# A change to a kernel

A Trainium2 kernel in raw Bass. Each change is traced through the code before it is run; then its result is given, and at the end why.

## The inputs

From the reference program:

~~~python
kernel_name = 'mk_gnn_preln_d1_gnn_r64_7d6331'
~~~

The reference program's inputs, by name, type and shape:

~~~text
x: float32 [100000, 128]
src: int32 [25000]
dst: int32 [25000]
edge_attr_20: float32 [25000, 20]
edge_weight: float32 [25000]
L0_gnn_W_in2f: float32 [128, 128]
L0_gnn_W_f1: float32 [20, 128]
L0_gnn_b_f1: float32 [128]
L0_gnn_W_f2: float32 [128, 128]
L0_gnn_b_f2: float32 [128]
L0_gnn_W_o1: float32 [128, 128]
L0_gnn_b_o1: float32 [128]
L0_gnn_W_o2: float32 [128, 128]
L0_gnn_b_o2: float32 [128]
~~~

## The kernel

This version passes the check below. Lines that stand in the diff are not repeated here, as marked.

~~~python
import math
from contextlib import ExitStack
import concourse.bass as bass
from concourse import mybir
F32 = mybir.dt.float32
BF16 = mybir.dt.bfloat16
I32 = mybir.dt.int32
ALU = mybir.AluOpType
ACT = mybir.ActivationFunctionType
P = 128
NODES = 100000
EDGES = 25000
D = 128
RBF = 20
LN_EPS = 1e-5
LN2 = math.log(2.0)
EXP_CAP = 2.0**60
RSQRT_MAGIC = float(0x5F3759DF)
NEWTON = 3
TPC = 4
CHUNK = TPC * P
CHUNKS = -(-EDGES // CHUNK)
TILES = CHUNKS * TPC
GROUP = 7
GROUPS = CHUNKS // GROUP
GT = GROUP * TPC
TAIL = EDGES - (CHUNKS - 1) * CHUNK
ZROWS = 2048
ZBLOCKS = -(-NODES // ZROWS)
DUMP = ZBLOCKS * ZROWS
CLEAR_GROUPS = 1 + (ZBLOCKS - GROUP) // (2 * GROUP)
assert GROUP + 2 * GROUP * (CLEAR_GROUPS - 1) == ZBLOCKS
ROWS = 1024
RPP = ROWS // P
BLOCK = RPP * D
BLOCKS = -(-NODES // ROWS)
HALVES = 2 * BLOCKS
SLOTS = 7
LAG = 2
BGROUP = SLOTS
BGROUPS = BLOCKS // BGROUP
HGROUP = 2 * BGROUP
assert CHUNKS == GROUP * GROUPS and BLOCKS == BGROUP * BGROUPS and ROWS == 2 * TPC * P
def gnn_layer(nc, x, src, dst, edge_attr, edge_weight, w_in2f, w_f1, b_f1, w_f2, b_f2, w_o1, b_o1, w_o2, b_o2, out):
    agg = nc.dram_tensor("agg", (DUMP + CHUNK, D), F32, kind="Internal").ap()
    src_padded = nc.dram_tensor("src_padded", (CHUNKS, CHUNK), I32, kind="Internal").ap()
    with ExitStack() as ctx:
        def sb(name, shape, dt=F32):
            return ctx.enter_context(nc.sbuf_tensor(name, shape, dt))
        def ps(name):
            return ctx.enter_context(nc.psum_tensor(name, [P, CHUNK], F32))
        def sem(name):
            return ctx.enter_context(nc.semaphore(name))
        rows_io = sb("rows_io", [P, TILES * D])
        agg_in_sb = rows_io[:, 0 : SLOTS * BLOCK].rearrange("p (k f) -> p k f", k=SLOTS)
        x_sb = sb("x_sb", [P, SLOTS, BLOCK])
        feats = sb("feats", [P, CHUNKS, TPC * RBF])
        src_all = sb("src_all", [P, GROUP, CHUNK], I32)
        dst_idx = sb("dst_idx", [P, TILES], I32)
        agg_idx = sb("agg_idx", [P, TILES], I32)
# ... lines 61 to 71 stand in the diff
        ln_b = sb("ln_b", [P, GT])
        rsq = sb("rsq", [P, GT])
        h = sb("h", [P, CHUNK])
        hT = sb("hT", [P, CHUNK])
        g = sb("g", [P, CHUNK])
        feat_in = sb("feat_in", [P, TPC * RBF])
        featT = sb("featT", [TPC * RBF, P])
        soft1 = sb("soft1", [P, CHUNK])
        act1 = sb("act1", [P, CHUNK])
        msg = sb("msg", [P, CHUNK])
        pairs = [sb(f"pairs{j}", [P, CHUNK - j * P]) for j in range(TPC)]
# ... lines 83 to 89 stand in the diff
        w2 = sb("w2", [P, D])
        wo1 = sb("wo1", [P, D])
        wo2 = sb("wo2", [P, D])
        half = sb("half", [P, 1])
        b1 = sb("b1", [P, 1])
# ... lines 95 to 116 stand in the diff
        s_src = sem("s_src")
        s_pad = sem("s_pad")
        s_wts = sem("s_wts")
        s_par = sem("s_par")
        s_bias = sem("s_bias")
        s_feat = sem("s_feat")
        s_zero = sem("s_zero")
        s_ident = sem("s_ident")
        s_iota = sem("s_iota")
        s_prep = sem("s_prep")
# ... lines 127 to 133 stand in the diff
        stored = [sem(f"stored{k}") for k in range(SLOTS)]
        bn_done = sem("bn_done")
        ln_step = sem("ln_step")
        h_done = sem("h_done")
        hT_ps = sem("hT_ps")
        hT_sb = sem("hT_sb")
        g_ps = sem("g_ps")
        g_sb = sem("g_sb")
        feat_sb = sem("feat_sb")
        fT_ps = sem("fT_ps")
        fT_sb = sem("fT_sb")
        a1_ps = sem("a1_ps")
        exp1 = sem("exp1")
        cap1 = sem("cap1")
        log1 = sem("log1")
# ... lines 149 to 155 stand in the diff
        aggT_ps = sem("aggT_ps")
        aggT_sb = sem("aggT_sb")
        z2_ps = sem("z2_ps")
        exp2 = sem("exp2")
        cap2 = sem("cap2")
        log2 = sem("log2")
# ... lines 162 to 167 stand in the diff
        def block_rows(ap, m):
            at = min(m * ROWS, NODES - ROWS) if isinstance(m, int) else m * ROWS
            return ap[bass.ds(at, ROWS), :].rearrange("(p r) d -> p (r d)", p=P)
        full = CHUNKS - 1
        full_edges = full * CHUNK
        @block.sync
        def _(sp):
            def load_rows(tile, v, s):
                sp.dma_start(tile[0:full, :], v[0:full_edges].rearrange("(n i) -> n i", i=CHUNK)).then_inc(s, 16)
                sp.dma_start(tile[full:CHUNKS, 0:TAIL], v[full_edges:EDGES].rearrange("(n i) -> n i", n=1)).then_inc(s, 16)
            sp.wait_ge(s_init, 1)
            load_rows(dst_rows, dst, s_dst)
            sp.wait_ge(s_init, 2)
            load_rows(src_rows, src, s_src)
            sp.wait_ge(s_init, 3)
# ... lines 183 to 189 stand in the diff
            sp.wait_ge(s_init, 5)
            for i in range(TPC):
                sp.dma_start(w1_at[i * RBF : (i + 1) * RBF, i, :], w_f1[:, :]).then_inc(s_par, 16)
# ... lines 193 to 199 stand in the diff
                sp.dma_start(src_all[:, c, :], src_padded[bass.ds(n, 1), :].to_broadcast([P, CHUNK])).then_inc(src_in[c], 16)
            for c in range(GROUP):
                load_src(c, c)
            sp.wait_ge(s_init, 6)
            def clear(zb):
                sp.dma_start(agg[bass.ds(zb * ZROWS, ZROWS), :].rearrange("(p r) d -> p (r d)", p=P), zeros).then_inc(s_zero, 16)
            dump = agg[DUMP : DUMP + CHUNK, :].rearrange("(p r) d -> p (r d)", p=P)
            sp.dma_start(dump, x_sb[:, 0, 0:CHUNK]).then_inc(s_zero, 16)
            for zb in range(GROUP):
                clear(zb)
# ... lines 210 to 216 stand in the diff
            with sp.Fori(1, CLEAR_GROUPS) as group:
                next_src(group, 2)
            with sp.Fori(CLEAR_GROUPS, GROUPS) as group:
                next_src(group, 0)
            def load_x(m, k):
                sp.dma_start(x_sb[:, k, :], block_rows(x, m)).then_inc(x_in[k], 16)
# ... lines 223 to 229 stand in the diff
            for m in range(SLOTS - LAG):
                load_agg(m, m)
            def turn(group, first=False, last=False):
                for k in range(BGROUP):
                    m = group * BGROUP + k
                    sp.wait_ge(added, 2 * m + 2)
                    if last and k == BGROUP - 1:
                        sp.wait_ge(stored[k - 1], 16 * BGROUPS)
                    sp.dma_start(block_rows(out, m), x_sb[:, k, :]).then_inc(stored[k], 16)
                    back = k - LAG
                    if back >= 0:
                        sp.wait_ge(stored[back], group * 16 + 16)
                    elif not first:
                        sp.wait_ge(stored[back % BGROUP], group * 16)
                    if not (last and back >= 0):
                        load_x(m + SLOTS - LAG, back % BGROUP)
                        load_agg(m + SLOTS - LAG, back % BGROUP)
            turn(0, first=True)
            with sp.Fori(1, BGROUPS - 1) as group:
                turn(group)
            turn(BGROUPS - 1, last=True)
            for k in range(BGROUP - LAG, BGROUP):
                sp.wait_ge(stored[k], 16 * BGROUPS)
# ... lines 253 to 262 stand in the diff
            for t in range(TILES):
                chunk = t // TPC
                c = chunk % GROUP
                if t % TPC == 0 and chunk >= GROUP:
                    gp.wait_ge(gathered[c], 16 * TPC * (chunk // GROUP))
                gp.indirect_dma_start(
                    rows_io[:, t * D : (t + 1) * D], None, x[:, :], bass.IndirectOffsetOnAxis(dst_idx[:, t : t + 1], 0)
                ).then_inc(gathered[c], 16)
            gp.wait_ge(s_zero, 16 * (ZBLOCKS + 1))
            for t in range(TILES):
# ... lines 273 to 285 stand in the diff
                act.activation(feat_in[:, :], feats[:, bass.ds(n, 1), :].rearrange("q n k -> q (n k)"), ACT.Copy).then_inc(feat_sb, 1)
            def evac_featT(n):
                act.wait_ge(fT_ps, n + 1)
                act.activation(featT[:, :], ps_fT, ACT.Copy).then_inc(fT_sb, 1)
            def exp_1(n):
                act.wait_ge(a1_ps, n + 1)
                act.activation(soft1[:, :], ps_a1[:, :], ACT.Exp, bias=b1[:, :]).then_inc(exp1, 1)
            def log_1(n):
                act.wait_ge(cap1, n + 1)
                act.activation(soft1[:, :], soft1[:, :], ACT.Ln, bias=half[:, :], scale=0.5).then_inc(log1, 1)
            def evac_hT(n):
                act.wait_ge(hT_ps, n + 1)
                act.activation(hT[:, :], ps_hT[:, :], ACT.Copy).then_inc(hT_sb, 1)
            def evac_g(n, first=False):
                if not first:
# ... lines 301 to 310 stand in the diff
                    copy_feats(n + 2)
                if ahead >= 1:
                    exp_1(n + 1)
            act.preload_act_table_set("natural_log_exp_and_others")
            act.wait_ge(s_feat, 32)
            act.wait_ge(s_init, 7)
            act.wait_ge(s_bias, 64)
            copy_feats(0)
            evac_featT(0)
            copy_feats(1)
            exp_1(0)
            step(0, first=True)
            with act.Fori(1, CHUNKS - 2) as n:
# ... lines 324 to 329 stand in the diff
                    act.activation(soft2[u % 2][:, :], soft2[u % 2][:, :], ACT.Ln, bias=half[:, :], scale=0.5).then_inc(log2, 1)
                if out_of & 1:
                    act.wait_ge(aggT_ps, b + 1)
                    act.activation(aggT[u % 2][:, :], ps_aggT[u % 2][:, :], ACT.Copy).then_inc(aggT_sb, 1)
                if out_of & 2:
                    act.wait_ge(z2_ps, b)
                    k = (u - 1) % 2
                    act.activation(soft2[k][:, :], ps_z2[k][:, :], ACT.Exp, bias=bo1[:, :]).then_inc(exp2, 1)
            for u in range(HGROUP):
                half_block(u, u, (1, 3)[u] if u < 2 else 7)
            with act.Fori(1, BGROUPS) as group:
                for u in range(HGROUP):
                    half_block(group * HGROUP + u, u, 7)
            half_block(HALVES, 0, 6)
            half_block(HALVES + 1, 1, 4)
        @block.tensor
        def _(pe):
            def transpose_feats(n):
                pe.wait_ge(feat_sb, n + 1)
                pe.transpose(ps_fT, feat_in[:, :], ident[:, :]).then_inc(fT_ps, 1)
            def filter_1(n, first=False):
                if not first:
                    pe.wait_ge(act1_sb, n)
                pe.wait_ge(fT_sb, n + 1)
# ... lines 354 to 371 stand in the diff
                    tr = pe.transpose(ps_hT[:, j * P : (j + 1) * P], h[:, j * P : (j + 1) * P], ident[:, :])
                tr.then_inc(hT_ps, 1)
            def in2f(n, first=False):
# ... lines 375 to 391 stand in the diff
                transpose_h(n)
                in2f(n, first)
# ... lines 394 to 402 stand in the diff
                else:
                    pe.wait_ge(s_wts, 32)
                for j in range(TPC):
# ... lines 406 to 412 stand in the diff
            step(0, first=True)
            step(1, second=True)
            with pe.Fori(2, CHUNKS - 1) as n:
                step(n)
            step(CHUNKS - 1, ahead=False)
            sum_pairs(CHUNKS - 1)
            def half_block(b, u, group, parts=7, early=False):
                if parts & 1:
                    k = u // 2
                    if u % 2 == 0:
                        pe.wait_ge(agg_in[k], group * 16 + 16)
                    for j in range(TPC):
                        at = (u % 2 * TPC + j) * D
                        tr = pe.transpose(ps_aggT[u % 2][:, j * P : (j + 1) * P], agg_in_sb[:, k, at : at + D], ident[:, :])
                    tr.then_inc(aggT_ps, 1)
                if parts & 4:
                    k = (u - 3) % 2
# ... lines 430 to 436 stand in the diff
                    pe.matmul(ps_z2[k][:, :], wo1[:, :], aggT[k][:, :], start=True, stop=True).then_inc(z2_ps, 1)
            pe.wait_ge(msgs_ready, CHUNKS)
            for u in range(HGROUP):
                half_block(u, u, 0, 1 if u < 1 else 3 if u < 3 else 7, early=u < 5)
            with pe.Fori(1, BGROUPS) as group:
                for u in range(HGROUP):
                    half_block(group * HGROUP + u, u, group)
            half_block(HALVES, 0, None, 6)
            half_block(HALVES + 1, 1, None, 4)
            half_block(HALVES + 2, 2, None, 4)
        @block.vector
        def _(dve):
            dve.memset(dst_rows, 0).then_inc(s_init, 1)
            dve.memset(src_rows, DUMP + CHUNK - 1).then_inc(s_init, 1)
            dve.memset(weight_rows[:, :], 0.0).then_inc(s_init, 1)
            dve.memset(w1_at[:, :, :], 0.0).then_inc(s_init, 1)
            dve.memset(feats[:, full, :], 0.0).then_inc(s_init, 1)
            dve.memset(zeros, 0.0).then_inc(s_init, 1)
            dve.memset(half[:, :], 0.5).then_inc(s_init, 1)
            mine = 0
            def own(instruction):
                nonlocal mine
                mine += 1
                instruction.then_inc(s_mine, 1)
                dve.wait_ge(s_mine, mine)
            def columns(table, bank):
                return dve.tensor_copy(table.rearrange("p (n j) -> p n j", j=TPC), bank[:, 0:TILES].rearrange("p (j n) -> p n j", j=TPC))
            dve.wait_ge(s_dst, 32)
            dve.tensor_copy(dst_rows_f[0:CHUNKS, :], dst_rows[0:CHUNKS, :]).then_inc(s_prep, 1)
# ... lines 466 to 497 stand in the diff
                for j in range(TPC):
                    bn = dve.bn_stats(stats[:, c * TPC + j, :], rows_io[:, tile_cols(n * TPC + j)])
                bn.then_inc(bn_done, 1)
            LN_STEPS = 12 + 3 * NEWTON
            def finish_stats(group):
                k = 0
                def then(instruction):
                    nonlocal k
                    k += 1
                    instruction.then_inc(ln_step, 1)
                    dve.wait_ge(ln_step, group * LN_STEPS + k)
                mean0, mean1, m20, m21 = (stats[:, :, i] for i in (1, 4, 2, 5))
                dve.wait_ge(bn_done, (group + 1) * GROUP)
                then(dve.tensor_tensor(mean[:, :], mean0, mean1, ALU.add))
                then(dve.tensor_tensor(ln_a[:, :], mean0, mean1, ALU.subtract))
                then(dve.tensor_tensor(var[:, :], m20, m21, ALU.add))
                then(dve.tensor_scalar(mean[:, :], mean[:, :], 0.5, None, ALU.mult))
                then(dve.scalar_tensor_tensor(ln_a[:, :], ln_a[:, :], 0.25, ln_a[:, :], ALU.mult, ALU.mult))
                then(dve.tensor_scalar(var[:, :], var[:, :], 1.0 / D, LN_EPS, ALU.mult, ALU.add))
                then(dve.tensor_tensor(var[:, :], var[:, :], ln_a[:, :], ALU.add))
                then(dve.tensor_single_scalar(ln_b[:, :].bitcast(I32), var[:, :].bitcast(I32), 1, ALU.logical_shift_right))
                then(dve.tensor_scalar(rsq[:, :].bitcast(I32), ln_b[:, :].bitcast(I32), -1.0, RSQRT_MAGIC, ALU.mult, ALU.add))
                for _ in range(NEWTON):
                    then(dve.tensor_tensor(ln_a[:, :], rsq[:, :], rsq[:, :], ALU.mult))
# ... lines 522 to 547 stand in the diff
                for j in range(TPC):
                    k, cols = c * TPC + j, slice(j * D, (j + 1) * D)
                    op = dve.scalar_tensor_tensor(msg[:, cols], ps_w[:, cols], scale[:, k : k + 1], g[:, cols], ALU.mult, ALU.mult)
                op.then_inc(msg_sb, 1)
            def centre(n, c):
                for j in range(TPC):
# ... lines 554 to 581 stand in the diff
            for c in range(GROUP):
                step(c, c, 0, first=c == 0)
            finish_stats(1)
            with dve.Fori(1, GROUPS - 1) as group:
                for c in range(GROUP):
                    step(group * GROUP + c, c, group)
# ... lines 588 to 594 stand in the diff
                        dve.wait_ge(o_ps, b - 3)
                    dve.wait_ge(log2, b - 1)
                    k = u % 2
                    dve.scalar_tensor_tensor(act2[k][:, :], ps_z2[k][:, :], bo1_ln2[:, :], soft2[k][:, :], ALU.add, ALU.max).then_inc(act2_sb, 1)
                if parts & 2:
                    dve.wait_ge(exp2, b)
                    k = (u - 1) % 2
                    dve.tensor_scalar(soft2[k][:, :], soft2[k][:, :], EXP_CAP, None, ALU.min).then_inc(cap2, 1)
# ... lines 603 to 609 stand in the diff
            for u in range(1, HGROUP):
                half_block(u, u, 0, 2 if u < 2 else 3 if u < 3 else 7, early=u < 4)
            with dve.Fori(1, BGROUPS) as group:
                for u in range(HGROUP):
                    half_block(group * HGROUP + u, u, group)
            half_block(HALVES, 0, BGROUPS)
            half_block(HALVES + 1, 1, BGROUPS, 5)
            half_block(HALVES + 2, 2, BGROUPS, 4)
_INS = [
    "x", "src", "dst", "edge_attr_20", "edge_weight", "L0_gnn_W_in2f", "L0_gnn_W_f1", "L0_gnn_b_f1",
    "L0_gnn_W_f2", "L0_gnn_b_f2", "L0_gnn_W_o1", "L0_gnn_b_o1", "L0_gnn_W_o2", "L0_gnn_b_o2",
]
def kernel(**inputs):
    import numpy as _np
    import concourse.bacc as _bacc
    from concourse import mybir as _mybir
    from concourse.bass_utils import run_bass_kernel_spmd as _run
    nc = _bacc.Bacc("TRN2", target_bir_lowering=False, num_devices=1)
    arrays, args = {}, []
    for name in _INS:
        a = _np.ascontiguousarray(inputs[name])
        arrays[f"in_{name}_dram"] = a
        args.append(nc.dram_tensor(f"in_{name}_dram", a.shape, _mybir.dt.from_np(a.dtype), kind="ExternalInput").ap())
    args.append(nc.dram_tensor("out_0_dram", (NODES, D), F32, kind="ExternalOutput").ap())
    gnn_layer(nc, *args)
    r = _run(nc, [arrays], core_ids=[0])
    return r.results[0]["out_0_dram"]
~~~

## The check

Each version is built for the chip and then run in the instruction-level simulator with its race detector on. The run must end, and the outputs must be finite and agree with the reference within bounds. A version can fail by a data race, a semaphore race, a deadlock, NaN or inf, wrong values, a read of memory that it has not written, or a refusal by the build. The simulator fills memory that was never written with NaN and refuses most reads of bytes that still belong to an earlier tile.

## Change 1, to the kernel above

~~~diff
--- before.py
+++ after.py
@@ -61,11 +61,16 @@
         src_cols = sb("src_cols", [P, 2, TILES])
         weight = sb("weight", [P, TILES])
         dump_row = sb("dump_row", [P, TPC])
+        dump_row_1 = sb("dump_row_1", [P, TPC])
         stats = sb("stats", [P, GT, 6])
         mean = sb("mean", [P, GT])
         per_edge = sb("per_edge", [P, 3, TPC + GT])
-        scale, src_now, src_less_dump = (per_edge[:, i, :] for i in range(3))
-        later = sb("later", [P, TPC])
+        src_now, src_less_dump, scale = (per_edge[:, i, :] for i in range(3))
+        count = sb("count", [P, TPC])
+        again = sb("again", [P, TPC])
+        last = sb("last", [P, 2, TPC])
+        last_before = sb("last_before", [P, 2, TPC])
+        last_bf = sb("last_bf", [P, TPC], BF16)
         picked = sb("picked", [P, TPC])
         var = sb("var", [P, GT])
         ln_a = sb("ln_a", [P, GT])
@@ -83,7 +88,9 @@
         aggT = [sb(f"aggT{k}", [P, CHUNK]) for k in range(2)]
         soft2 = [sb(f"soft2{k}", [P, CHUNK]) for k in range(2)]
         act2 = [sb(f"act2{k}", [P, CHUNK]) for k in range(2)]
+        onward = [None, aggT[0][:, 0:P], aggT[0][:, P : 3 * P], aggT[1][:, 0 : 3 * P]]
         ident = sb("ident", [P, P])
+        ident_bf = sb("ident_bf", [P, P], BF16)
         ones_bf = sb("ones_bf", [P, P], BF16)
         w_in = sb("w_in", [P, D])
         w1_at = sb("w1_at", [TPC * RBF, TPC, D])
@@ -95,22 +102,24 @@
         bo1 = sb("bo1", [P, 1])
         b1_ln2 = sb("b1_ln2", [P, 1])
         bo1_ln2 = sb("bo1_ln2", [P, 1])
-        bias_rows = [sb(f"bias_rows{k}", [P, D]) for k in range(2)]
-        bias_bf = [sb(f"bias_bf{i}", [P, D], BF16) for i in range(3)]
-        bias_parts = [sb(f"bias_parts{k}", [P, D], BF16) for k in range(2)]
+        b2_rows = sb("b2_rows", [P, D])
+        bo2_rows = sb("bo2_rows", [P, D])
+        b2_bf = [sb(f"b2_bf{i}", [P, D], BF16) for i in range(3)]
+        b2_parts = sb("b2_parts", [P, TPC, D], BF16)
         dst_rows = hT[:, :].bitcast(I32)
         dst_rows_f = g
         src_rows = act1[:, :].bitcast(I32)
         src_rows_f = soft1
         weight_rows = msg
         zeros = x_sb[:, 0:2, :]
-        later_mask = x_sb[:, 2, 0:CHUNK]
+        pair_mask = x_sb[:, 2, 0:CHUNK]
         dump_i = x_sb[:, 3, 0:TPC].bitcast(I32)
-        bank = [ps(f"bank{k}") for k in range(7)]
+        bank = [ps(f"bank{k}") for k in range(6)]
         ps_mask = ps("ps_mask")
-        ps_hT, ps_g, ps_a1, ps_w, ps_sum = bank[0:5]
+        ps_hT, ps_g, ps_a1, ps_w, ps_sum, ps_last = bank
         ps_fT = ps_hT[0 : TPC * RBF, 0:P]
         ps_aggT, ps_z2, ps_o = bank[0:2], bank[2:4], bank[4:6]
+        seen = sem("seen")
         s_mine = sem("s_mine")
         s_init = sem("s_init")
         s_dst = sem("s_dst")
@@ -127,7 +136,7 @@
         s_pprep = sem("s_pprep")
         agg_done = sem("agg_done")
         gathered = [sem(f"gathered{c}") for c in range(GROUP)]
-        scattered = sem("scattered")
+        scattered = [sem(f"scattered{j}") for j in range(TPC)]
         src_in = [sem(f"src_in{c}") for c in range(GROUP)]
         x_in = [sem(f"x_in{k}") for k in range(SLOTS)]
         agg_in = [sem(f"agg_in{k}") for k in range(SLOTS)]
@@ -149,7 +158,12 @@
         act1_sb = sem("act1_sb")
         w_ps = sem("w_ps")
         pairs_sb = sem("pairs_sb")
+        last_sb = sem("last_sb")
+        last_ps = sem("last_ps")
+        onward_sb = sem("onward_sb")
         picked_sb = sem("picked_sb")
+        chosen = sem("chosen")
+        rows_set = sem("rows_set")
         msg_sb = sem("msg_sb")
         sum_ps = sem("sum_ps")
         msgs_ready = sem("msgs_ready")
@@ -162,6 +176,7 @@
         act2_sb = sem("act2_sb")
         o_ps = sem("o_ps")
         added = sem("added")
+        biased = sem("biased")
         block = ctx.enter_context(nc.Block())
         def tile_cols(t):
             return bass.ds(t * D, D)
@@ -183,7 +198,7 @@
             load_rows(weight_rows, edge_weight, s_wts)
             for tile, v in ((b1, b_f1), (bo1, b_o1)):
                 sp.dma_start(tile[:, :], v.rearrange("(p a) -> p a", a=1)).then_inc(s_bias, 16)
-            for tile, v in zip(bias_rows, (b_f2, b_o2)):
+            for tile, v in ((b2_rows, b_f2), (bo2_rows, b_o2)):
                 sp.dma_start(tile[:, :], v.rearrange("(a d) -> a d", a=1).to_broadcast([P, D])).then_inc(s_bias, 16)
             for tile, v in ((w_in, w_in2f), (w2, w_f2), (wo1, w_o1), (wo2, w_o2)):
                 sp.dma_start(tile[:, :], v[:, :]).then_inc(s_par, 16)
@@ -193,7 +208,7 @@
             by_quad = edge_attr[0:full_edges, :].rearrange("(n q i) k -> q n (i k)", q=P, i=TPC)
             sp.dma_start(feats[:, 0:full, :], by_quad).then_inc(s_feat, 16)
             sp.dma_start(feats[0 : TAIL // TPC, full, :], edge_attr[full_edges:EDGES, :].rearrange("(q i) k -> q (i k)", i=TPC)).then_inc(s_feat, 16)
-            sp.wait_ge(s_src, 32)
+            sp.wait_ge(s_prep, 4)
             sp.dma_start(src_padded[:, :], src_rows[0:CHUNKS, :]).then_inc(s_pad, 16)
             sp.wait_ge(s_pad, 16)
             def load_src(n, c):
@@ -210,7 +225,7 @@
             def next_src(group, clears):
                 for c in range(GROUP):
                     n = group * GROUP + c
-                    sp.wait_ge(pairs_sb, n - GROUP + 1)
+                    sp.wait_ge(onward_sb, n - GROUP + 1)
                     load_src(n, c)
                     for i in range(clears):
                         clear(n * clears - GROUP * (clears - 1) + i)
@@ -223,7 +238,7 @@
             def load_agg(m, k):
                 sp.dma_start(agg_in_sb[:, k, :], block_rows(agg, m)).then_inc(agg_in[k], 16)
             sp.wait_ge(s_zero, 16 * (ZBLOCKS + 1))
-            sp.wait_ge(s_prep, 5)
+            sp.wait_ge(s_prep, 6)
             for m in range(SLOTS - LAG):
                 load_x(m, m)
             sp.wait_ge(agg_done, 1)
@@ -253,10 +268,12 @@
         @block.gpsimd
         def _(gp):
             gp.memset(ident[:, :], 0.0).then_inc(s_ident, 1)
-            gp.memset(later_mask, 0.0).then_inc(s_ident, 1)
-            gp.wait_ge(s_ident, 2)
+            gp.memset(pair_mask, 0.0).then_inc(s_ident, 1)
+            gp.memset(ident_bf[:, :], 0.0).then_inc(s_ident, 1)
+            gp.wait_ge(s_ident, 3)
+            gp.affine_select(out=ident_bf[:, :], in_=ident_bf[:, :], compare_op=ALU.not_equal, fill=1.0, base=0, pattern=[[-1, P]], channel_multiplier=1).then_inc(s_ident, 1)
             gp.affine_select(out=ident[:, :], in_=ident[:, :], compare_op=ALU.not_equal, fill=1.0, base=0, pattern=[[-1, P]], channel_multiplier=1).then_inc(s_ident, 1)
-            gp.affine_select(out=later_mask, in_=later_mask, compare_op=ALU.is_ge, fill=1.0, base=0, pattern=[[-1, CHUNK]], channel_multiplier=1).then_inc(s_ident, 1)
+            gp.affine_select(out=pair_mask, in_=pair_mask, compare_op=ALU.is_ge, fill=1.0, base=-1, pattern=[[-1, CHUNK]], channel_multiplier=1).then_inc(s_ident, 1)
             gp.iota(dump_i, pattern=[[P, TPC]], base=DUMP, channel_multiplier=1).then_inc(s_iota, 1)
             gp.memset(ones_bf[:, :], 1.0).then_inc(s_iota, 1)
             gp.wait_ge(s_prep, 2)
@@ -273,13 +290,20 @@
                 chunk, j = divmod(t, TPC)
                 if j == 0:
                     gp.wait_ge(msgs_ready, chunk + 1)
-                    if chunk:
-                        gp.wait_ge(scattered, 16 * TPC * chunk)
+                    gp.wait_ge(rows_set, chunk + 1)
+                if chunk:
+                    gp.wait_ge(scattered[j], 16 * chunk)
                 gp.indirect_dma_start(
                     agg[:, :], bass.IndirectOffsetOnAxis(agg_idx[:, t : t + 1], 0), rows_io[:, t * D : (t + 1) * D], None, compute_op=ALU.add
-                ).then_inc(scattered, 16)
-            gp.wait_ge(scattered, 16 * TILES)
+                ).then_inc(scattered[j], 16)
+            for j in range(TPC):
+                gp.wait_ge(scattered[j], 16 * CHUNKS)
             gp.sem_inc(agg_done, 1)
+            with gp.Fori(0, BGROUPS) as group:
+                for k in range(BGROUP):
+                    gp.wait_ge(x_in[k], group * 16 + 16)
+                    rows = x_sb[:, k, :].rearrange("p (r d) -> p r d", d=D)
+                    gp.tensor_tensor(rows, rows, bo2_rows[:, :].rearrange("p (a d) -> p a d", a=1).to_broadcast([P, RPP, D]), ALU.add).then_inc(biased, 1)
         @block.scalar
         def _(act):
             def copy_feats(n):
@@ -301,10 +325,16 @@
                     act.wait_ge(msg_sb, n)
                 act.wait_ge(g_ps, n + 1)
                 act.activation(g[:, :], ps_g[:, :], ACT.Copy).then_inc(g_sb, 1)
+            def evac_sum(n):
+                act.wait_ge(sum_ps, n + 1)
+                act.sem_inc(seen, 1)
+                act.activation(rows_io[:, bass.ds(n * CHUNK, CHUNK)], ps_sum[:, :], ACT.Copy).then_inc(msgs_ready, 1)
             def step(n, first=False, ahead=2):
                 evac_hT(n)
                 log_1(n)
                 evac_g(n, first)
+                if not first:
+                    evac_sum(n - 1)
                 if ahead >= 1:
                     evac_featT(n + 1)
                 if ahead >= 2:
@@ -324,6 +354,7 @@
                 step(n)
             step(CHUNKS - 2, ahead=1)
             step(CHUNKS - 1, ahead=0)
+            evac_sum(CHUNKS - 1)
             def half_block(b, u, out_of=3):
                 if out_of & 4:
                     act.wait_ge(cap2, b - 1)
@@ -354,18 +385,18 @@
                 for i in range(TPC):
                     mm = pe.matmul(ps_a1[:, i::TPC], w1_at[:, i, :], featT[:, :], start=True, stop=True)
                 mm.then_inc(a1_ps, 1)
-            def rows_product(bank, lhs, w, parts):
+            def rows_product(bank, lhs, w, parts=None):
+                if parts is not None:
+                    pe.matmul(bank[:, :], ones_bf[:, :], parts, start=True, stop=True)
                 for j in range(TPC):
                     tile = bank[:, j * D : (j + 1) * D]
-                    if parts is not None:
-                        pe.matmul(tile, ones_bf[:, :], parts[:, :], start=True, stop=False)
-                    mm = pe.matmul(tile, lhs[:, j * P : (j + 1) * P], w[:, :], start=parts is None, stop=True)
+                    mm = pe.matmul(tile, lhs[:, j * P : (j + 1) * P], w[:, :], start=parts is None, stop=True, skip_group_check=parts is not None)
                 return mm
             def filter_2(n, first=False):
                 if not first:
                     pe.wait_ge(msg_sb, n)
                 pe.wait_ge(act1_sb, n + 1)
-                rows_product(ps_w, act1, w2, bias_parts[0]).then_inc(w_ps, 1)
+                rows_product(ps_w, act1, w2, b2_parts[:, :, :].rearrange("p j d -> p (j d)")).then_inc(w_ps, 1)
             def transpose_h(n):
                 pe.wait_ge(h_done, n + 1)
                 for j in range(TPC):
@@ -375,17 +406,25 @@
                 if not first:
                     pe.wait_ge(g_sb, n)
                 pe.wait_ge(hT_sb, n + 1)
-                rows_product(ps_g, hT, w_in, None).then_inc(g_ps, 1)
+                rows_product(ps_g, hT, w_in).then_inc(g_ps, 1)
             def sum_pairs(n, first=False):
                 if not first:
                     pe.wait_ge(msgs_ready, n)
+                    pe.wait_ge(onward_sb, n)
                 pe.wait_ge(pairs_sb, n + 1)
                 pe.wait_ge(msg_sb, n + 1)
                 for to in range(TPC):
-                    for j in range(to + 1):
-                        at = (to - j) * P
-                        mm = pe.matmul(ps_sum[:, to * D : (to + 1) * D], pairs[j][:, at : at + P], msg[:, j * D : (j + 1) * D], start=j == 0, stop=j == to)
+                    terms = [(pairs[j][:, (to - j) * P : (to - j + 1) * P], msg[:, j * D : (j + 1) * D]) for j in range(to + 1)]
+                    if not first:
+                        terms += [(onward[i][:, to * P : (to + 1) * P], rows_io[:, bass.ds((n - 1) * CHUNK + i * D, D)]) for i in range(to + 1, TPC)]
+                    for q, (lhs, rhs) in enumerate(terms):
+                        mm = pe.matmul(ps_sum[:, to * D : (to + 1) * D], lhs, rhs, start=q == 0, stop=q == len(terms) - 1)
                 mm.then_inc(sum_ps, 1)
+            def spread_last(n):
+                pe.wait_ge(last_sb, n + 1)
+                for j in range(TPC - 1):
+                    mm = pe.matmul(ps_last[:, j * P : (j + 1) * P], last_bf[:, j : j + 1].to_broadcast([P, P]), ident_bf[:, :], start=True, stop=True)
+                mm.then_inc(last_ps, 1)
             def step(n, first=False, second=False, ahead=True):
                 if not first:
                     sum_pairs(n - 1, first=second)
@@ -394,9 +433,11 @@
                 if ahead:
                     transpose_feats(n + 1)
                 filter_2(n, first)
+                if not first:
+                    spread_last(n)
                 if ahead:
                     filter_1(n + 1)
-            pe.wait_ge(s_ident, 4)
+            pe.wait_ge(s_ident, 6)
             for k, rows in enumerate((dst_rows_f, src_rows_f, weight_rows)):
                 if k < 2:
                     pe.wait_ge(s_prep, (1, 3)[k])
@@ -406,7 +447,7 @@
                     tr = pe.transpose(bank[k][:, j * CHUNKS : (j + 1) * CHUNKS], rows[0:CHUNKS, j * P : (j + 1) * P], ident[0:CHUNKS, 0:CHUNKS])
                 tr.then_inc(s_pprep, 1)
             pe.wait_ge(s_par, 16 * 8)
-            pe.wait_ge(s_prep, 5)
+            pe.wait_ge(s_prep, 6)
             pe.wait_ge(s_iota, 2)
             transpose_feats(0)
             filter_1(0, first=True)
@@ -430,7 +471,7 @@
                     if not early:
                         pe.wait_ge(added, b - 4)
                     pe.wait_ge(act2_sb, b - 2)
-                    rows_product(ps_o[k], act2[k], wo2, bias_parts[1]).then_inc(o_ps, 1)
+                    rows_product(ps_o[k], act2[k], wo2).then_inc(o_ps, 1)
                 if parts & 2:
                     k = (u - 1) % 2
                     pe.wait_ge(aggT_sb, b)
@@ -466,32 +507,36 @@
             dve.wait_ge(s_pprep, 1)
             columns(dst_idx[:, :], bank[0]).then_inc(s_prep, 1)
             dve.wait_ge(s_src, 32)
-            dve.tensor_copy(src_rows_f[0:CHUNKS, :], src_rows[0:CHUNKS, :]).then_inc(s_prep, 1)
-            dve.wait_ge(s_ident, 4)
-            own(dve.tensor_copy(ps_mask[:, :], later_mask))
+            dve.tensor_scalar(src_rows_f[0:CHUNKS, :], src_rows[0:CHUNKS, :], 1.0, None, ALU.add).then_inc(s_prep, 1)
+            dve.wait_ge(s_prep, 3)
+            dve.tensor_copy(src_rows[0:CHUNKS, :], src_rows_f[0:CHUNKS, :]).then_inc(s_prep, 1)
+            dve.wait_ge(s_ident, 6)
+            own(dve.tensor_copy(ps_mask[:, :], pair_mask))
             dve.wait_ge(s_iota, 1)
             own(dve.tensor_copy(dump_row[:, :], dump_i))
+            own(dve.tensor_scalar(dump_row_1[:, :], dump_row[:, :], 1.0, None, ALU.add))
             dve.wait_ge(s_pprep, 3)
             own(columns(src_cols[:, 0, :], bank[1]))
             tiles = "p (n j) -> p n j"
             own(dve.tensor_tensor(
                 src_cols[:, 1, :].rearrange(tiles, j=TPC), src_cols[:, 0, :].rearrange(tiles, j=TPC),
-                dump_row[:, :].rearrange("p (a j) -> p a j", a=1).to_broadcast([P, CHUNKS, TPC]), ALU.subtract,
+                dump_row_1[:, :].rearrange("p (a j) -> p a j", a=1).to_broadcast([P, CHUNKS, TPC]), ALU.subtract,
             ))
             own(dve.memset(per_edge[:, :, :], 0.0))
             columns(weight[:, :], bank[2]).then_inc(s_prep, 1)
             dve.wait_ge(s_bias, 64)
             own(dve.tensor_scalar(b1_ln2[:, :], b1[:, :], -LN2, None, ALU.add))
             own(dve.tensor_scalar(bo1_ln2[:, :], bo1[:, :], -LN2, None, ALU.add))
-            for rows, parts in zip(bias_rows, bias_parts):
-                own(dve.memset(parts[:, :], 0.0))
-                for i in range(3):
-                    own(dve.tensor_copy(bias_bf[i][:, :], rows[:, :]))
-                    if i < 2:
-                        own(dve.tensor_tensor(rows[:, :], rows[:, :], bias_bf[i][:, :], ALU.subtract))
-                    own(dve.tensor_copy(parts[32 * i : 32 * i + 1, :], bias_bf[i][32 * i : 32 * i + 1, :]))
+            own(dve.memset(b2_parts[:, :, :], 0.0))
+            for i in range(3):
+                own(dve.tensor_copy(b2_bf[i][:, :], b2_rows[:, :]))
+                if i < 2:
+                    own(dve.tensor_tensor(b2_rows[:, :], b2_rows[:, :], b2_bf[i][:, :], ALU.subtract))
+                one = slice(32 * i, 32 * i + 1)
+                own(dve.tensor_copy(b2_parts[one, :, :], b2_bf[i][one, :].rearrange("p (a d) -> p a d", a=1).to_broadcast([1, TPC, D])))
+            own(dve.memset(again[:, :], 0.0))
             dve.wait_ge(s_pad, 16)
-            dve.wait_ge(s_prep, 4)
+            dve.wait_ge(s_prep, 5)
             dve.nop().then_inc(s_prep, 1)
             def stats_of(n, c, group):
                 dve.wait_ge(gathered[c], 16 * TPC * (group + 1))
@@ -522,26 +567,41 @@
                     then(dve.scalar_tensor_tensor(ln_a[:, :], ln_a[:, :], -0.5, var[:, :], ALU.mult, ALU.mult))
                     then(dve.scalar_tensor_tensor(rsq[:, :], ln_a[:, :], 1.5, rsq[:, :], ALU.add, ALU.mult))
                 then(dve.tensor_copy(per_edge[:, :, 0:TPC], per_edge[:, :, GT:]))
-                then(dve.tensor_copy(per_edge[:, 1:3, TPC:], src_cols[:, :, bass.ds(group * GT, GT)]))
+                then(dve.tensor_copy(per_edge[:, 0:2, TPC:], src_cols[:, :, bass.ds(group * GT, GT)]))
                 then(dve.tensor_tensor(scale[:, TPC:], rsq[:, :], weight[:, bass.ds(group * GT, GT)], ALU.mult))
                 assert k == LN_STEPS
-            def find_pairs(n, c, group):
-                before = group + 1 if c else group
-                dve.wait_ge(src_in[(c - 1) % GROUP], before * 16)
-                if not (isinstance(n, int) and n == 0):
+            def find_pairs(n, c, group, first=False):
+                dve.wait_ge(src_in[c], group * 16 + 16)
+                if not first:
                     dve.wait_ge(sum_ps, n)
                 for j in range(TPC):
-                    k = c * TPC + j
+                    k = (c + 1) * TPC + j
                     op = dve.scalar_tensor_tensor(
-                        pairs[j][:, :], src_all[:, (c - 1) % GROUP, j * P :], src_now[:, k : k + 1], ps_mask[:, 0 : CHUNK - j * P],
-                        ALU.is_equal, ALU.mult, accum_out=later[:, j : j + 1],
+                        pairs[j][:, :], src_all[:, c, j * P :], src_now[:, k : k + 1], ps_mask[:, 0 : CHUNK - j * P],
+                        ALU.is_equal, ALU.mult, accum_out=count[:, j : j + 1],
                     )
                 op.then_inc(pairs_sb, 1)
+                dve.tensor_copy(last_before[:, :, :], last[:, :, :])
                 dve.wait_ge(pairs_sb, n + 1)
-                dve.scalar_tensor_tensor(picked[:, :], later[:, :], 0.0, src_less_dump[:, c * TPC : (c + 1) * TPC], ALU.is_equal, ALU.mult).then_inc(picked_sb, 1)
-            def set_rows(n):
-                dve.wait_ge(picked_sb, n + 1)
-                dve.tensor_tensor(agg_idx[:, bass.ds(n * TPC, TPC)], picked[:, :], dump_row[:, :], ALU.add)
+                now = slice((c + 1) * TPC, (c + 2) * TPC)
+                twice = count[:, :].rearrange("p (a j) -> p a j", a=1).to_broadcast([P, 2, TPC])
+                dve.tensor_scalar(last_bf[:, :], count[:, :], 1.0, None, ALU.is_equal).then_inc(last_sb, 1)
+                dve.scalar_tensor_tensor(last[:, :, :], twice, 1.0, per_edge[:, 0:2, now], ALU.is_equal, ALU.mult).then_inc(picked_sb, 1)
+            def find_onward(n, c):
+                dve.wait_ge(last_ps, n + 1)
+                dve.wait_ge(picked_sb, n + 2)
+                for i in range(1, TPC):
+                    op = dve.scalar_tensor_tensor(
+                        onward[i], src_all[:, c, 0 : i * P], last_before[:, 0, i : i + 1], ps_last[:, 0 : i * P],
+                        ALU.is_equal, ALU.mult, accum_out=again[:, i : i + 1],
+                    )
+                op.then_inc(onward_sb, 1)
+                dve.wait_ge(onward_sb, n + 1)
+                set_rows(n, last_before[:, 1, :])
+            def set_rows(n, of_last):
+                dve.scalar_tensor_tensor(picked[:, :], again[:, :], 0.0, of_last, ALU.is_equal, ALU.mult).then_inc(chosen, 1)
+                dve.wait_ge(chosen, n + 1)
+                dve.tensor_tensor(agg_idx[:, bass.ds(n * TPC, TPC)], picked[:, :], dump_row[:, :], ALU.add).then_inc(rows_set, 1)
             def messages(n, c):
                 dve.wait_ge(w_ps, n + 1)
                 dve.wait_ge(g_sb, n + 1)
@@ -554,28 +614,20 @@
                     k = c * TPC + j
                     op = dve.tensor_scalar(h[:, j * P : (j + 1) * P], rows_io[:, tile_cols(n * TPC + j)], mean[:, k : k + 1], 0.0, ALU.subtract, ALU.max)
                 op.then_inc(h_done, 1)
-            def add_pairs(n):
-                dve.wait_ge(sum_ps, n + 1)
-                dve.wait_ge(msg_sb, n + 1)
-                dve.tensor_tensor(rows_io[:, bass.ds(n * CHUNK, CHUNK)], ps_sum[:, :], msg[:, :], ALU.add).then_inc(msgs_ready, 1)
-            def step(n, c, group, first=False, now=True, lead=True):
-                if not first:
-                    find_pairs(n - 1, c, group)
+            def step(n, c, group, first=False, lead=True):
+                if not first:
                     messages(n - 1, c)
-                    set_rows(n - 1)
-                if now:
-                    if not first:
-                        dve.wait_ge(hT_ps, n)
-                    centre(n, c)
-                    dve.wait_ge(exp1, n + 1)
-                    dve.tensor_scalar(soft1[:, :], soft1[:, :], EXP_CAP, None, ALU.min).then_inc(cap1, 1)
+                    dve.wait_ge(hT_ps, n)
+                centre(n, c)
+                dve.wait_ge(exp1, n + 1)
+                dve.tensor_scalar(soft1[:, :], soft1[:, :], EXP_CAP, None, ALU.min).then_inc(cap1, 1)
                 if lead:
                     stats_of(n + GROUP, c, group + 1)
-                if now:
-                    dve.wait_ge(log1, n + 1)
-                    dve.scalar_tensor_tensor(act1[:, :], ps_a1[:, :], b1_ln2[:, :], soft1[:, :], ALU.add, ALU.max).then_inc(act1_sb, 1)
-                if not first:
-                    add_pairs(n - 1)
+                dve.wait_ge(log1, n + 1)
+                dve.scalar_tensor_tensor(act1[:, :], ps_a1[:, :], b1_ln2[:, :], soft1[:, :], ALU.add, ALU.max).then_inc(act1_sb, 1)
+                find_pairs(n, c, group, first)
+                if not first:
+                    find_onward(n - 1, c)
             for c in range(GROUP):
                 stats_of(c, c, 0)
             finish_stats(0)
@@ -588,7 +640,11 @@
                 finish_stats(group + 1)
             for c in range(GROUP):
                 step((GROUPS - 1) * GROUP + c, c, GROUPS - 1, lead=False)
-            step(CHUNKS, GROUP, GROUPS - 1, now=False, lead=False)
+            messages(CHUNKS - 1, GROUP)
+            dve.memset(again[:, :], 0.0).then_inc(onward_sb, 1)
+            dve.wait_ge(onward_sb, CHUNKS)
+            dve.wait_ge(picked_sb, CHUNKS)
+            set_rows(CHUNKS - 1, last[:, 1, :])
             def half_block(b, u, group, parts=7, early=False):
                 if parts & 1:
                     if not early:
@@ -603,7 +659,7 @@
                 if parts & 4:
                     v = (u - 3) % HGROUP
                     if v % 2 == 0:
-                        dve.wait_ge(x_in[v // 2], (group + 1 if u >= 3 else group) * 16)
+                        dve.wait_ge(biased, (group if u >= 3 else group - 1) * BGROUP + v // 2 + 1)
                     dve.wait_ge(o_ps, b - 2)
                     rows = x_sb[:, v // 2, (v % 2) * CHUNK : (v % 2 + 1) * CHUNK]
                     dve.tensor_tensor(rows, ps_o[v % 2][:, :], rows, ALU.add).then_inc(added, 1)
~~~

### Trace

1. Hunks in order.
   - Buffers: `dump_row_1`, `count`, `again`, `last`, `last_before`, `last_bf`, `ident_bf`, `b2_parts` are new, `later` goes, and the `per_edge` rows are permuted. `onward` aliases `aggT`.
   - PSUM: six `bank` plus `ps_mask`; `ps_last` is bank 5.
   - Semaphores: `seen`, `scattered[j]`, `last_sb`, `last_ps`, `onward_sb`, `chosen`, `rows_set`, `biased`.
   - sync: store of `src_padded` after `s_prep` 4; `load_src` after `onward_sb`.
   - gpsimd: third identity, mask base -1, per-tile scatter waits, bias add on `x_sb`.
   - scalar: `evac_sum`.
   - tensor: one wide bias matmul, onward terms, `spread_last`.
   - vector: src+1, new `find_pairs`, `find_onward`, `set_rows`, epilogue, `biased` waits.

2. Setup counts. `s_prep` runs 1 `dst_rows_f`, 2 `dst_idx`, 3 `src_rows_f`, 4 `src_rows`, 5 `weight`, 6 nop. The waits are 2 (gpsimd), 3 (transpose of src), 4 (store), 5 (before the nop), 6 (PE, sync). `s_ident` is three memsets plus three selects, and PE and DVE wait 6. All agree.

3. Do the masks and indices mean the right thing? The select keeps 0 where p - col - 1 >= 0 and fills 1 where col >= p, so self is included and `count == 1` marks the last occurrence. Indices carry +1, and `dump_row_1` removes it, so `src_less_dump` is src - dump_row. A padded edge holds DUMP+511. Its last copy is tile 3, partition 127, whose dump row is that same row, so indices stay unique. Values near 100864 are exact in fp32.

4. Scatter overlap: tile j of chunk n waits `scattered[j]` >= 16n. The queue passes those waits in order, so tiles 0..j of chunk n-1 have landed. Of chunk n-1, only tiles i > j can overlap. `onward[i]` covers columns 0 to i*P of chunk n, masked by `ps_last`, so exactly those rows are carried on and the earlier copy goes to its dump row. The DMA page of the Trainium skill warns that overlapping accumulates on one row lose a write; this selection closes that hazard.

5. PE, ACT, DVE cycle, n=1. DVE `messages(0)` brings `msg_sb` to 1. PE `sum_pairs(0)` brings `sum_ps` to 1. ACT `evac_sum(0)` follows `evac_g(1)`, which needs `hT_sb` 2, which needs `h_done` 2 from `centre(1)`. DVE then does `act1`, and `find_pairs(1)` (`sum_ps` 1) brings `last_sb` to 2. PE `spread_last(1)` needs 2 and brings `last_ps` to 1, and `find_onward(0)` waits 1. No cycle.
   - Middle n: `sum_pairs(n-1)` needs `msgs_ready` n-1 and `onward_sb` n-1, both from step n-1.
   - Last: `sum_pairs(48)` needs `onward_sb` 48, given by `find_onward(47)`; the epilogue memset makes 49 and `rows_set` reaches 49.

6. Buffer reuse. `ps_sum` is rewritten after `msgs_ready` n. `last_bf` is rewritten after `find_onward` has waited for `last_ps`. `src_all` slot of chunk m is reloaded after `onward_sb` m+1, while its last reader made m. `aggT` is written by ACT only after PE has waited `msgs_ready` 49. None of these is open.

7. Operands. `find_pairs` and `find_onward` each take one PSUM tensor input plus SBUF, which the PSUM page's one-PSUM-input limit on VectorE permits. The bias matmul is 512 columns, one bank. The four fp32 matmuls that follow use `start=False` and add onto bits already set. `last_bf` broadcast against `ident_bf` gives `last[n]` on every partition. The bias add on gpsimd reads SBUF only. Space grows by under 2 KiB and the printed tensors total near 200 KiB against about 208.

8. Who writes each new buffer before its first read? `again` is memset, and its column 0 stays 0. `count` is filled by four `accum_out` columns and waited by `pairs_sb`. `onward` is not read in `sum_pairs(0, first=True)`. `dump_row_1` is written under `own`.

9. `last`: its only writer is `dve.scalar_tensor_tensor(last[:, :, :], twice, 1.0, ...)` inside `find_pairs`. Its first reader is `dve.tensor_copy(last_before[:, :, :], last[:, :, :])`, a few lines above in the same function, with no `first` guard. The call is `find_pairs(n, c, group, first)`, made unconditionally in `step`, including `step(0, 0, 0, first=True)`. There `first` drops only the `sum_ps` wait. So on chunk 0 the copy reads 8 words per partition that nothing wrote.

10. Could an unseen line clear it? `last` and `last_before` are names born in this change, so a memset would have to be an added line. The added setup memsets name `b2_parts` and `again` only. `last` is its own `sb` tensor and aliases nothing.

11. Does the value matter? `last_before` from chunk 0 is never consumed: `find_onward` is skipped in step 0, and step 1 overwrites it. The output would stay finite. The check, however, counts a read of unwritten memory as a failure in itself, and the bytes copied are NaN. `own(dve.memset(per_edge[:, :, :], 0.0))` guards the same kind of first-trip copy, `per_edge[:, :, GT:]` in `finish_stats(0)`.

12. Remaining places. `biased`: at `HALVES + 1`, v is 12 and the wait is (14-1)*7+6+1 = 98, which equals the 98 gpsimd additions. `x_in[k]` for the next group cannot rise before `stored[k]`, so the bias is added once per load. `seen` is never waited on, which is harmless. The copy from `last` followed by its overwrite stays in order on one DVE queue. For the copy in step 1, `last` of chunk 0 is ordered by `sum_ps` 1, which follows `msg_sb` 1, a later DVE completion.

13. Weighing: the pipeline, the scatter rule and the counts hold as traced. One fault is certain on every schedule: the copy from `last` in step 0, before any writer. It is met early, in the first chunk. The likely report is a read of never-written memory, with NaN on the way as the nearest other name. A pass is possible only if a dead copy of unwritten bytes is tolerated.

Verdict before the run: it reads memory that it has not written, or goes out of bounds (chance of passing: 10 in 100).

### Result

The version read memory that it had not written, or went out of bounds.

~~~text
RuntimeError: Attempt to read data for sbuf tensor last (id: 21) accessed memory that's uninitialized
~~~

## Trying a fix

Step 9 found it: the message's `last` is the source of `dve.tensor_copy(last_before[:, :, :], last[:, :, :])` in `find_pairs`, run unguarded at chunk 0. A repair must supply an earlier write or omit that copy; its result is unused, so the existing `first` flag can guard it.

~~~diff
--- before.py
+++ after.py
@@ -582,5 +582,6 @@
                     )
                 op.then_inc(pairs_sb, 1)
-                dve.tensor_copy(last_before[:, :, :], last[:, :, :])
+                if not first:
+                    dve.tensor_copy(last_before[:, :, :], last[:, :, :])
                 dve.wait_ge(pairs_sb, n + 1)
                 now = slice((c + 1) * TPC, (c + 2) * TPC)
~~~

Chunk 0 now writes `last` without reading it. Chunk 1 copies it into `last_before`, after its `sum_ps` wait and before `find_onward(0)` reads the copy behind `picked_sb` 2. The skipped copy carries no semaphore, so no count or space total changes. The remaining risk is a second fault in later code that the first run never reached, such as the broadcast matmul operand or the overlapping scatters; both trace as ordered, so a pass is likely. Chance of passing: 82 in 100.

The patched version failed with a data race.

~~~text
RaceCondition: Single-core race (core 0)
WRITE(last) without proper synchronization with prior op READ(last) which is DVE instruction #114, but this WRITE is only synchronized with DVE instructions through #113.
Prior Instruction I-3306 : DVE TensorCopy out=[dt.float32@last_before_set:[[8, 128], [1, 8]]] in=[dt.float32@last_set:[[8, 128], [1, 8]]] 
Current Instruction I-3309 : DVE TensorScalarPtr out=[dt.float32@last_set:[[8, 128], [1, 8]]] in=[dt.float32@count_set:[[4, 128], [0, 2], [1, 4]], 1, dt.float32@per_edge_set+8:[[96, 128], [32, 2], [1, 4]]] op0=AluOpType.is_equal reverse0=False op1=AluOpType.mult reverse1=False apply_transpose=False is_tensor_scalar_addr=False is_scalar_tensor_tensor=True is_tensor_tensor_scan=False negate_second_output=False  update:S[picked_sb]++1
~~~

### A second try, on top of the first

The uninitialised read is gone; an ordering fault that it hid now shows. The message gives the `tensor_copy` into `last_before` as the prior READ of `last`, DVE instruction #114, and says the later WRITE, the `scalar_tensor_tensor` with `update:S[picked_sb]++1`, is synchronized only through #113. In `find_pairs` the last pair operation carries `pairs_sb`; the copy follows it with no semaphore, and `dve.wait_ge(pairs_sb, n + 1)` therefore covers everything up to the pair operation but not the copy. Queue order, on which step 12 relied, is not accepted as completion. The change set this off by placing the copy after the counted instruction. A repair must bring the copy under a wait or an explicit drain that precedes the write. Moving it ahead of the pair loop does so with the existing wait and no new count.

~~~diff
--- before.py
+++ after.py
@@ -575,4 +575,5 @@
                 if not first:
                     dve.wait_ge(sum_ps, n)
+                    dve.tensor_copy(last_before[:, :, :], last[:, :, :])
                 for j in range(TPC):
                     k = (c + 1) * TPC + j
@@ -582,6 +583,4 @@
                     )
                 op.then_inc(pairs_sb, 1)
-                if not first:
-                    dve.tensor_copy(last_before[:, :, :], last[:, :, :])
                 dve.wait_ge(pairs_sb, n + 1)
                 now = slice((c + 1) * TPC, (c + 2) * TPC)
~~~

The copy now precedes the instruction that raises `pairs_sb`, so the existing wait covers it before `last` is written. It still reads `last` after `sum_ps` n, which follows `msg_sb` n and so the earlier write. The old `last_before` was last read before the `chosen` wait in `set_rows`, so overwriting it is ordered. `picked`, `again` and `count` also meet a later wait before reuse. The remaining risk is a fault further on, in the scatters or the second phase. Chance of passing: 83 in 100.

The patched version passed the check.

The run confirms, in the simulator and not on a chip, that both faults are gone: the guard removes the first read, and the existing `pairs_sb` wait now covers the copy before the overwrite. The two patches mend both with no new semaphore; the guard changes no value that is used, so for the first fault it only satisfies the check. It gives up issuing the copy between the last pair operation and that wait. The printed lines show no other place to mend, and the other hunks were not tested alone.

## Why change 1 failed

The check's rule decides the first fault: a VectorE copy's read of SBUF never written is refused, used or not. The race report shows the second rule: a later write of the same bytes by the same engine, here VectorE, needs a wait or an explicit drain that covers the earlier read; program order alone does not pass.

Before the change `find_pairs` kept no result for the next chunk: `later` was filled in each chunk and read behind the `pairs_sb` wait.

`find_onward` is skipped in step 0, and chunk 1's copy replaces all of `last_before` before `find_onward(0)` reads it, so by the code the stale words reach no output on a chip (not run). Whether a chip would let the overwrite of `last` pass the copy's read was not run either.

The trace in hindsight. Step 9 decided the first fault, and step 11 rightly added that the bytes copied at chunk 0 are never consumed.

Step 12 is false for the check where it says "The copy from `last` followed by its overwrite stays in order on one DVE queue": the second run refused that order. Step 13 therefore names only the first fault; a check that tolerated the dead copy would still have refused this overwrite. Step 12's order of chunk 1's copy by `sum_ps` 1 holds in the patched version, which keeps the copy after that wait.

Step 10 is false where it says "The added setup memsets name `b2_parts` and `again` only": gpsimd's added `gp.memset(ident_bf[:, :], 0.0)` and `gp.memset(pair_mask, 0.0)` are setup memsets too. None of the four names `last`, so its conclusion stands. Step 1's "third identity" is a miscount: `ident_bf` is the second, beside `ident`. Step 2's list leaves out PE's `s_prep` wait for 1 and DVE's own wait for 3; both agree with the counts.

The counts recheck: `s_prep` 6, `onward_sb` 48 + 1 = 49, `biased` 13 × 7 + 6 + 1 = 98. The patched version keeps the printed pipeline, scatter and bias lines, so its pass supports steps 4 to 7 and the rest of step 12 for the simulator only.

When a change adds a buffer that carries one trip's result to the next, check that the copy out of it is skipped, or its source set, on the first trip, and that a counted wait (or, on one engine, an explicit drain) covers the copy before the source is overwritten; the simulator refuses the read even if the copied value is never used.
